# State-space token layer, multi-head attention and top-2 expert layer over chunks

A Trainium2 kernel in raw Bass, and a series of changes to it. Each change is traced through the code, then its result is given.

The kernel builds tokens from state-space parameters, holds them in `tok` as 16 tiles of 128 rows plus a class tile `CLS`, and runs attention over 8 chunks of two tiles with 16 heads each. Every engine has its own instruction stream in one block: the sync queue moves data, TensorE multiplies and transposes into the eight banks of `ps`, ScalarE takes exponentials and high parts, VectorE does maxima, normalisation, low parts and layer-norm statistics, and the pool engine fills constants and copies class columns. Named semaphores carry the ordering between the streams; most thresholds are linear in the chunk index `c` or the head index `j`, so each stream must raise a fixed number of counts per chunk. A final loop of 17 trips normalises each tile of `tok`, selects two experts per row and adds their output before the tiles are stored.

## The inputs

The reference program's inputs, by name, type and shape:

~~~text
x: float32 [8, 256, 64, 2]
cls_tok: float32 [1, 1, 512]
L0_tok_log_dt: float32 [256]
L0_tok_B_ri: float32 [256, 64, 2]
L0_tok_inv_A_real: float32 [256, 64]
L0_tok_A_imag: float32 [256, 64]
L0_attn_Wq: float32 [512, 512]
L0_attn_bq: float32 [512]
L0_attn_Wk: float32 [512, 512]
L0_attn_bk: float32 [512]
L0_attn_Wv: float32 [512, 512]
L0_attn_bv: float32 [512]
L0_attn_Wo: float32 [512, 512]
L0_attn_bo: float32 [512]
L0_attn_spiral_weight: float32 [16]
L0_attn_helix_rotation: float32 [512]
L0_ffn_router_w: float32 [512, 8]
L0_ffn_router_b: float32 [8]
L0_ffn_expert_w: float32 [8, 512, 512]
L0_ffn_expert_b: float32 [8, 512]
L0_ffn_out_w: float32 [512, 512]
L0_ffn_out_b: float32 [512]
~~~

## The kernel

This version passes the check below. Parts that the changes do not touch are left out, as marked.

~~~python
from contextlib import ExitStack
import concourse.bass as bass
from concourse import mybir
F32 = mybir.dt.float32
F32R = mybir.dt.float32r
ALU = mybir.AluOpType
ACT = mybir.ActivationFunctionType
AX_X = mybir.AxisListType.X
P = 128
BANK = 512
EPS = 1e-5
TWO_PI_HI = 6.28125
TWO_PI_LO = 0.0019353071795864769
PI_SAFE = 3.1415925
ROUND_MAGIC = 12582912.0
def vit_tower_kernel(nc, x, cls_tok, log_dt, B_ri, inv_A_real, A_imag, Wq, bq, Wk, bk, Wv, bv, Wo, bo,
                     spiral, rot, router_w, router_b, expert_w, expert_b, out_w, out_b, out):
    NB, NH_SSM, NS, _ = x.shape
    D = Wq.shape[0]
    NHEAD = spiral.shape[0]
    DH = D // NHEAD
    NE = router_w.shape[1]
    KC = D // P
    HPC = P // DH
    HALVES = NH_SSM // P
    BODY = HALVES * P
    KEYS = BODY + 1
    KPAD = KEYS + 1
    S2 = 2 * NS
    NA = 8
    NBP = D // NA
    NLOW = NBP // 2
    PIECE = 8
    TILES = NB * HALVES
    CLS = TILES
    HB = 16
    NHB = P // 2 // HB
    RESTACK = 16 * 2 * 4 * HPC
    assert S2 == P and NBP * NA == D and NB * NA == 64 and HALVES == 2 and DH == 32
    with ExitStack() as whole:
        def sb(scope, name, shape, dt=F32):
            return scope.enter_context(nc.sbuf_tensor(name, shape, dt))
        def sem(name):
            return whole.enter_context(nc.semaphore(name))
        ps = whole.enter_context(nc.psum_tensor("ps", [P, 8, BANK], F32))
# ... lines 46 to 98 left out
        u_sb = sb(at, "u_sb", [P, D])
        pclsT = sb(at, "pclsT", [P, BODY])
        pccT = sb(at, "pccT", [P, P])
        pcls = sb(at, "pcls", [P, HALVES, NHEAD])
        pc = sb(at, "pc", [NHEAD, KPAD])
        ptc = sb(at, "ptc", [P, HALVES, NHEAD])
        ocls = sb(at, "ocls", [P, KC, NB])
        negmax = sb(at, "negmax", [P, 4, HALVES])
        rowsum = sb(at, "rowsum", [P, 4, HALVES])
        rrec = sb(at, "rrec", [P, 4, HALVES])
        cstat = sb(at, "cstat", [NHEAD, 4])
        lnst = sb(at, "lnst", [P, HALVES, 6])
        lnmv = sb(at, "lnmv", [P, HALVES, 2])
        lnr = sb(at, "lnr", [P, 2, HALVES])
        mhalf = sb(at, "mhalf", [P, HALVES])
        ones = sb(at, "ones", [P, HALVES, HPC])
        qblk_hi = sb(at, "qblk_hi", [P, KC, P], F32R)
        qblk_lo = sb(at, "qblk_lo", [P, KC, P], F32R)
        late = ExitStack()
        prb = sb(late, "prb", [P, 4, HALVES, KPAD])
        pts = sb(late, "pts", [P, 8, HALVES, KPAD])
        late.close()
        setup = ExitStack()
# ... lines 122 to 149 left out
        psum_ = sb(ffn, "psum_", [P, 4])
        top8 = sb(ffn, "top8", [P, 8])
        idx8 = sb(ffn, "idx8", [P, 8], mybir.dt.uint32)
        idxf = sb(ffn, "idxf", [P, 2])
        gates = sb(ffn, "gates", [P, 2, NE])
        s = {}
        for n in ("c_cls ld_par ld_x0 ld_x1 ld_w0 ld_w1 ld_cls ld_rot ld_wv ld_bo c_ident c_ones c_fix c_mask "
                  "a_exp a_sin a_wsc a_whi a_tr a_so a_expc a_v a_hiT a_hiqk a_exps a_pt a_ot a_wvhi a_fin "
                  "d_par d_coef d_pow d_rl d_up d_lp d_wlo d_so d_rot d_ln d_x d_loT d_loqk d_max d_rc d_norm "
                  "d_scm d_scn d_ptc d_tck d_ot d_res d_qb d_wvlo d_vb d_u d_fin "
                  "p_coef p_pow p_pc p_ptc p_mask "
                  "t_w t_tr t_mm t_x t_qk t_v t_sc t_tc t_op t_s t_tp t_tck t_pv t_wv t_vb t_u t_fin "
                  "m_tok m_out "
                  "f_ld f_const f_d f_pow f_dx f_tx f_ax f_tr f_dl f_ae f_te f_dp f_ag f_dg f_tc f_ac f_to f_do").split():
            s[n] = sem(n)
        s_rq = [sem(f"m_restack{i}") for i in range(KC // 2)]
        s_row = [sem(f"m_row{i}") for i in range(2)]
        tok_dram = nc.dram_tensor("tok_dram", [HALVES, P, 64, NBP], F32).ap()
        block = whole.enter_context(nc.Block())
        bc = lambda ap, shape: ap.broadcast_to(shape)
        @block.sync
        def _(sp):
            whole.enter_context(nc.allow_non_contiguous_dma(reason="a few hundred words of parameters"))
            sp.dma_start(ldt[:, :], log_dt.rearrange("(f p) -> p f", p=P)).then_inc(s["ld_par"], 16)
            sp.dma_start(iar[:, :, :], inv_A_real.rearrange("(f p) n -> p f n", p=P)).then_inc(s["ld_par"], 16)
            sp.dma_start(aim[:, :, :], A_imag.rearrange("(f p) n -> p f n", p=P)).then_inc(s["ld_par"], 16)
            sp.dma_start(b_in[:, :, :, :], B_ri.rearrange("(f p) n r -> p f n r", p=P)).then_inc(s["ld_par"], 16)
            sp.dma_start(x_in[:, :, :, :], x[:, 0:P].rearrange("c p n r -> p c n r")).then_inc(s["ld_x0"], 16)
            sp.dma_start(rcol[:, 0, :], rot.rearrange("(k p) -> p k", p=P)).then_inc(s["ld_rot"], 16)
            for j in range(HPC):
                sp.dma_start(rcol[j * DH:(j + 1) * DH, 1, :],
                             spiral.rearrange("(k j) -> j k", j=HPC)[j:j + 1, :].broadcast_to([DH, KC])
                             ).then_inc(s["ld_rot"], 16)
            sp.dma_start(q_bias[:, :], bq.rearrange("(k p) -> p k", p=P)).then_inc(s["ld_rot"], 16)
            sp.dma_start(k_bias[:, :], bk.rearrange("(k p) -> p k", p=P)).then_inc(s["ld_rot"], 16)
            sp.dma_start(w_raw[:, 0, :, :], Wq.rearrange("(o p) i -> p o i", p=P)).then_inc(s["ld_w0"], 16)
            sp.dma_start(w_raw[:, 1, :, :], Wk.rearrange("(o p) i -> p o i", p=P)).then_inc(s["ld_w1"], 16)
            sp.dma_start(bv_col[:, :], bv.rearrange("(k p) -> p k", p=P)).then_inc(s["ld_rot"], 16)
            sp.wait_ge(s["c_cls"], 1)
            sp.dma_start(tok[0:NB, CLS, :], cls_tok[0, :, :].broadcast_to([NB, D])).then_inc(s["ld_cls"], 16)
            sp.wait_ge(s["p_coef"], 1)
            sp.dma_start(x_in[:, :, :, :], x[:, P:2 * P].rearrange("c p n r -> p c n r")).then_inc(s["ld_x1"], 16)
            for hf in range(HALVES):
                for hb in range(NHB):
                    n = hf * NHB + hb
# ... lines 195 to 199 left out
                for hp in range(2):
                    for c in range(NB):
                        r0 = hp * 64 + c * NA
                        sp.dma_start(
                            tok[hp * 64:hp * 64 + 64, c * HALVES + hf, :].rearrange("h (a b) -> h a b", a=NA),
                            tok_dram[hf, r0:r0 + NA, :, :].rearrange("a h b -> h a b")).then_inc(s["m_tok"], 16)
            sp.wait_ge(s["t_mm"], HALVES * NHB)
            sp.wait_ge(s["m_tok"], 16 * 2 * NB * HALVES)
            sp.dma_start(w_raw2[:, 0, :, :], Wv.rearrange("(o p) i -> p o i", p=P)).then_inc(s["ld_wv"], 16)
            sp.dma_start(w_raw2[:, 1, :, :], Wo.rearrange("(o p) i -> p o i", p=P)).then_inc(s["ld_wv"], 16)
            sp.dma_start(bo_row[:, :], bo.rearrange("(a d) -> a d", a=1)).then_inc(s["ld_bo"], 16)
            def restack(c, first):
                for pair in range(KC // 2):
                    k0 = 2 * pair
                    sp.wait_ge(s["d_loqk"], c * 2 * KC + 4 * pair + 4)
                    for src2, dst, n in (((q_hi, q_lo, q_hi, q_lo), q4, BODY), ((k_hi, k_hi, k_lo, k_lo), k4, KPAD)):
                        for r, src in enumerate(src2):
                            for j in range(HPC):
                                sp.dma_start(
                                    dst[r * DH:(r + 1) * DH, k0 * HPC + j:(k0 + 2) * HPC:HPC, 0:n].bitcast(F32),
                                    src[j * DH:(j + 1) * DH, k0:k0 + 2, 0:n].bitcast(F32)).then_inc(s_rq[pair], 16)
            restack(0, True)
            with sp.Fori(1, NB) as c:
# ... lines 223 to 230 left out
            for t in range(TILES + 1):
                sp.wait_ge(s["f_do"], t + 1)
                if t < TILES:
                    st = t % 2
                    sp.dma_start(out[t // 2, 1 + st * P:1 + st * P + P, :], tok[:, t, :]).then_inc(s["m_out"], 16)
                else:
                    sp.dma_start(out[:, 0, :], tok[0:NB, CLS, :]).then_inc(s["m_out"], 16)
            sp.wait_ge(s["m_out"], (TILES + 1) * 16)
        @block.gpsimd
        def _(pool):
            pool.memset(tok[:, CLS, :], 0.0).then_inc(s["c_cls"], 1)
            nc.gpsimd.memset(ident[:, :], 0.0).then_inc(s["c_ident"], 1)
            pool.wait_ge(s["c_ident"], 1)
            nc.gpsimd.affine_select(out=ident[:, :], in_=ident[:, :], compare_op=ALU.not_equal, fill=1.0, base=0,
                                    pattern=[[-1, P]], channel_multiplier=1).then_inc(s["c_ident"], 1)
            for hf in range(HALVES):
                pool.wait_ge(s["ld_x0" if hf == 0 else "ld_x1"], 16)
                if hf == 0:
                    pool.wait_ge(s["d_coef"], 1)
                else:
                    pool.wait_ge(s["d_lp"], NB)
                xr, xi = x_in[:, :, :, 0], x_in[:, :, :, 1]
                gr = bc(g[:, hf, 0, :].unsqueeze(1), [P, NB, NS])
                gi = bc(g[:, hf, 1, :].unsqueeze(1), [P, NB, NS])
                base = 6 * hf
                cr, cim = coef[:, :, 0, :], coef[:, :, 1, :]
                pool.tensor_tensor(ctmp[:, :, :], xi, gi, ALU.mult).then_inc(s["p_pow"], 1)
                pool.tensor_tensor(cr, xr, gr, ALU.mult).then_inc(s["p_pow"], 1)
                pool.wait_ge(s["p_pow"], base + 2)
                pool.tensor_tensor(cr, cr, ctmp[:, :, :], ALU.subtract).then_inc(s["p_pow"], 1)
                pool.wait_ge(s["p_pow"], base + 3)
                pool.tensor_tensor(ctmp[:, :, :], xi, gr, ALU.mult).then_inc(s["p_pow"], 1)
                pool.tensor_tensor(cim, xr, gi, ALU.mult).then_inc(s["p_pow"], 1)
                pool.wait_ge(s["p_pow"], base + 5)
                pool.tensor_tensor(cim, cim, ctmp[:, :, :], ALU.add).then_inc(s["p_pow"], 1)
                pool.wait_ge(s["p_pow"], base + 6)
                pool.tensor_copy(ctmp[:, 0, 0:1], ident[:, 0:1]).then_inc(s["p_coef"], 1)
            pool.wait_ge(s["t_mm"], HALVES * NHB)
            pool.wait_ge(s["m_tok"], 16 * 2 * NB * HALVES)
            pool.memset(mhalf[:, :], -0.5).then_inc(s["c_ones"], 1)
            pool.memset(ones[:, :, :], 1.0).then_inc(s["c_fix"], 1)
            pool.memset(mask[:, :, :], 1.0).then_inc(s["c_fix"], 1)
            pool.memset(pclsT[:, :], 0.0).then_inc(s["c_fix"], 1)
            pool.memset(pccT[:, :], 0.0).then_inc(s["c_fix"], 1)
            pool.memset(e16[:, :], 0.0).then_inc(s["c_fix"], 1)
            pool.memset(u_sb[:, :], 0.0).then_inc(s["c_fix"], 1)
            pool.wait_ge(s["c_fix"], 6)
            pool.affine_select(out=mask[:, :, :], in_=mask[:, :, :], compare_op=ALU.is_ge, fill=0.0, base=0,
                               pattern=[[P, KC], [-DH, P]], channel_multiplier=1).then_inc(s["p_mask"], 1)
            for t, n in ((pclsT, BODY), (pccT, P)):
                pool.affine_select(out=t[:, :], in_=t[:, :], compare_op=ALU.not_equal, fill=1.0, base=-NHEAD,
                                   pattern=[[0, n]], channel_multiplier=1).then_inc(s["c_ones"], 1)
            pool.memset(e16[:, NHEAD:NHEAD + 1], 1.0).then_inc(s["c_ones"], 1)
            pool.wait_ge(s["p_mask"], 1)
            pool.affine_select(out=mask[:, :, :], in_=mask[:, :, :], compare_op=ALU.is_ge, fill=0.0, base=DH - 1,
                               pattern=[[-P, KC], [DH, P]], channel_multiplier=-1).then_inc(s["c_mask"], 1)
            def ln_pow(n):
                pool.wait_ge(s["d_ln"], n * 5 + 5)
                pool.tensor_tensor(lnr[:, 1, :], lnr[:, 0, :], mhalf[:, :], ALU.pow).then_inc(s["p_pow"], 1)
            ln_pow(0)
            ln_pow(1)
            def keep_cls(c, j):
                pool.wait_ge(s["d_norm"], c * NHEAD + j + 1)
                column = prb[:, j % 4, :, BODY]
                pool.tensor_tensor(pcls[:, :, j], column, ones[:, :, 0], ALU.mult).then_inc(s["p_pc"], 1)
            def cls_cols(c, gr):
                if gr == 0:
                    pool.wait_ge(s["d_ptc"], c + 1)
                column = ptc[:, :, gr * HPC:(gr + 1) * HPC].rearrange("p t h -> p h t")
                pool.tensor_tensor(pts[:, (gr * HPC) % 8:(gr * HPC) % 8 + HPC, :, BODY], column, ones[:, :, :].rearrange("p t h -> p h t"), ALU.mult
                                   ).then_inc(s["p_ptc"], 1)
            def body(c, first, last):
                for j in range(NHEAD):
                    if j == 1:
                        if not first:
                            pool.wait_ge(s["t_tck"], c)
                    if j >= 1:
                        keep_cls(c, j - 1)
                    if j == 4:
                        if not first:
                            pool.wait_ge(s["t_pv"], c * KC)
                        cls_cols(c, 0)
                        cls_cols(c, 1)
                        if not last:
                            ln_pow(c + 2)
                    if j == 11:
                        pool.wait_ge(s["t_pv"], c * KC + 1)
                        cls_cols(c, 2)
                    if j == 15:
                        pool.wait_ge(s["t_pv"], c * KC + 2)
                        cls_cols(c, 3)
                keep_cls(c, NHEAD - 1)
# ... lines 323 to 335 left out
        def _(act):
            act.wait_ge(s["ld_par"], 64)
            act.activation(prm[:, 0, :, :], iar[:, :, :], ACT.Exp).then_inc(s["a_exp"], 1)
            act.activation(dt2[:, 0, :], ldt[:, :], ACT.Exp).then_inc(s["a_exp"], 1)
# ... lines 340 to 342 left out
            def w_scale(raw, scale):
                for o in range(KC):
                    act.activation(raw[:, o, :], raw[:, o, :], ACT.Copy, scale=scale[:, o:o + 1]
                                   ).then_inc(s["a_wsc"], 1)
            def w_hi(dst, sem_hi, sem_t, n, bank0):
                for ic in range(KC):
                    act.wait_ge(s[sem_t], n * KC + ic + 1)
                    act.activation(dst[:, ic, :], ps[:, bank0 + ic, :], ACT.Copy).then_inc(s[sem_hi], 1)
            act.wait_ge(s["ld_w0"], 16)
            act.wait_ge(s["d_rot"], 5)
            w_scale(w_raw[:, 0], q_scale)
            w_hi(wqT_hi, "a_whi", "t_w", 0, 4)
            act.wait_ge(s["ld_w1"], 16)
            w_scale(w_raw[:, 1], k_scale)
            w_hi(wkT_hi, "a_whi", "t_w", 1, 4)
            def turned(n, dst, col):
                act.wait_ge(s["t_tr"], n + 1)
                act.activation(dst[:, :, col:col + 4], ps[:, n % 4, :].rearrange("p (q h) -> p h q", q=4),
                               ACT.Copy).then_inc(s["a_tr"], 1)
# ... lines 362 to 378 left out
            def hi_xT(n, bank, st):
                act.wait_ge(s["t_x"], n + 1)
                act.activation(xT_hi[:, :, st * P:st * P + P], ps[:, bank, :].rearrange("p (k t) -> p k t", k=KC),
                               ACT.Copy).then_inc(s["a_hiT"], 1)
# ... lines 383 to 387 left out
            def hi_qk(c, m):
                dst, bias = (q_hi, q_bias) if m % 2 == 0 else (k_hi, k_bias)
                act.wait_ge(s["t_qk"], c * 2 * KC + m + 1)
                act.activation(dst[:, m // 2, :], ps[:, 6 + m % 2, 0:KPAD], ACT.Identity,
                               bias=bias[:, m // 2:m // 2 + 1]).then_inc(s["a_hiqk"], 1)
# ... lines 393 to 396 left out
            def exp_unit(c, j):
                act.wait_ge(s["d_max"], c * NHEAD + j + 1)
                for st in range(HALVES):
                    e = act.activation(prb[:, j % 4, st, 0:KEYS], ps[:, 2 * (j % 2) + st, 0:KEYS], ACT.Exp,
                                       bias=negmax[:, j % 4, st:st + 1], accum_out=rowsum[:, j % 4, st:st + 1])
                e.then_inc(s["a_exps"], 1)
            def keep_pt(c, j):
                act.wait_ge(s["t_tp"], c * NHEAD + j + 1)
                act.activation(pts[:, j % 8, :, 0:BODY], ps[:, 4, :].rearrange("p (t s) -> p t s", t=2),
                               ACT.Copy).then_inc(s["a_pt"], 1)
            def keep_v(c, st):
                act.wait_ge(s["t_v"], c * HALVES + st + 1)
                act.activation(v_sb[:, st, :], ps[:, 7, :], ACT.Copy).then_inc(s["a_v"], 1)
            def hi_ot(c, gr):
                act.wait_ge(s["t_pv"], c * KC + gr + 1)
                act.activation(oT_hi[:, gr, :], ps[:, 5, 0:BODY], ACT.Copy).then_inc(s["a_ot"], 1)
            def body(c, first, last):
                for j in range(NHEAD):
                    if j >= 4 or not first:
                        act.wait_ge(s["t_tp"], c * NHEAD + j - 3)
                        act.wait_ge(s["p_pc"], c * NHEAD + j - 3)
                    exp_unit(c, j)
                    if j >= 2:
                        if j == 2 and not first:
                            act.wait_ge(s["t_pv"], c * KC - 1)
                        if j == 10:
                            act.wait_ge(s["t_pv"], c * KC + 1)
                        if j == 14:
                            act.wait_ge(s["t_pv"], c * KC + 2)
                        keep_pt(c, j - 2)
                    elif not first:
                        keep_pt(c - 1, NHEAD - 2 + j)
                    if j == 0:
                        act.wait_ge(s["d_scm"], c + 1)
                        act.activation(pc[:, 0:KEYS], ps[0:NHEAD, 6, 0:KEYS], ACT.Exp, bias=cstat[:, 0:1],
                                       accum_out=cstat[:, 1:2]).then_inc(s["a_expc"], 1)
                    if j == 2:
                        if not first:
                            act.wait_ge(s["t_pv"], c * KC)
                        keep_v(c, 0)
                    if j == 3:
                        if not first:
                            hi_ot(c - 1, 3)
                        keep_v(c, 1)
                    if j == 7 and not last:
                        act.wait_ge(s["t_v"], (c + 1) * HALVES)
                        hi_xT((c + 1) * HALVES + 1, 6, 0)
                        hi_xT((c + 1) * HALVES + 2, 7, 1)
                    if j in (7, 11, 15):
                        if j == 7 and not first:
                            act.wait_ge(s["t_op"], c * HALVES)
                        hi_ot(c, (j - 7) // 4)
                    if j >= 8 and not last:
                        m = j - 8
                        if m % 4 == 0:
                            act.wait_ge(s_rq[m // 4], RESTACK * (c + 1))
                        if m == 0:
                            act.wait_ge(s["t_sc"], c + 1)
                        hi_qk(c + 1, m)
# ... lines 456 to 476 left out
        def _(dve):
            n_par = [0]
            def link(ins):
                n_par[0] += 1
                ins.then_inc(s["d_par"], 1)
                dve.wait_ge(s["d_par"], n_par[0])
            dve.wait_ge(s["ld_rot"], 16 * (4 + HPC))
            for i, (dst, shift) in enumerate(((2, 0.0), (3, 0.25))):
                t = prm[:, 7, 0, i * 16:i * 16 + KC]
# ... lines 486 to 503 left out
            for hf in range(HALVES):
                dve.tensor_scalar(e_[:, hf, :], e_[:, hf, :], dt2[:, 1, hf:hf + 1], None, ALU.mult).then_inc(s["d_par"], 1)
                dve.tensor_scalar(v_[:, hf, :], aim[:, hf, :], dt2[:, 1, hf:hf + 1], None, ALU.mult).then_inc(s["d_par"], 1)
            n_par[0] += 4
            dve.wait_ge(s["d_par"], n_par[0])
# ... lines 509 to 529 left out
            def w_lo(dst, hi, sem_hi, sem_lo, n, bank0):
                for ic in range(KC):
                    dve.wait_ge(s[sem_hi], n * KC + ic + 1)
                    dve.tensor_tensor(dst[:, ic, :], ps[:, bank0 + ic, :], hi[:, ic, :].bitcast(F32), ALU.subtract
                                      ).then_inc(s[sem_lo], 1)
            n_pow = [0]
            def step(ins):
                n_pow[0] += 1
                ins.then_inc(s["d_pow"], 1)
                dve.wait_ge(s["d_pow"], n_pow[0])
# ... lines 540 to 596 left out
            def ln(n, tiles, rows):
                for i, t in enumerate(tiles):
                    dve.bn_stats(lnst[0:rows, i, :], tok[0:rows, t, :]).then_inc(s["d_ln"], 1)
                for i in range(2):
                    dve.wait_ge(s["d_ln"], n * 5 + 2)
                    dve.bn_aggr(lnmv[0:rows, i, :], lnst[0:rows, i, :]).then_inc(s["d_ln"], 1)
                dve.wait_ge(s["d_ln"], n * 5 + 4)
                dve.tensor_scalar(lnr[0:rows, 0, :], lnmv[0:rows, :, 1], EPS, None, ALU.add).then_inc(s["d_ln"], 1)
            def ln_apply(n, tiles, rows):
                dve.wait_ge(s["p_pow"], 12 + n + 1)
                for i, t in enumerate(tiles):
                    dve.tensor_scalar(xhat[0:rows, i, :], tok[0:rows, t, :], lnmv[0:rows, i, 0:1],
                                      lnr[0:rows, 1, i:i + 1], ALU.subtract, ALU.mult).then_inc(s["d_x"], 1)
            dve.wait_ge(s["ld_cls"], 16)
            dve.memset(lnr[:, 0, :], 1.0).then_inc(s["d_qb"], 1)
            dve.wait_ge(s["d_qb"], 1)
# ... lines 613 to 617 left out
            def lo_xT(n, bank, st):
                dve.wait_ge(s["a_hiT"], n + 1)
                dve.tensor_tensor(xT_lo[:, :, st * P:st * P + P], ps[:, bank, :].rearrange("p (k t) -> p k t", k=KC),
                                  xT_hi[:, :, st * P:st * P + P].bitcast(F32), ALU.subtract).then_inc(s["d_loT"], 1)
            dve.wait_ge(s["a_hiT"], 1)
            dve.tensor_tensor(xT_lo[:, :, BODY:KPAD],
                              ps[:, 7, 0:KC * NB].rearrange("p (k t) -> p k t", k=KC)[:, :, 0:2],
                              xT_hi[:, :, BODY:KPAD].bitcast(F32), ALU.subtract).then_inc(s["d_loT"], 1)
            lo_xT(1, 6, 0)
            lo_xT(2, 7, 1)
            def lo_qk(c, m):
                dst, hi, bias = (q_lo, q_hi, q_bias) if m % 2 == 0 else (k_lo, k_hi, k_bias)
                dve.wait_ge(s["a_hiqk"], c * 2 * KC + m + 1)
                dve.scalar_tensor_tensor(out=dst[:, m // 2, :], in0=ps[:, 6 + m % 2, 0:KPAD],
                                         scalar=bias[:, m // 2:m // 2 + 1], in1=hi[:, m // 2, :].bitcast(F32),
                                         op0=ALU.add, op1=ALU.subtract).then_inc(s["d_loqk"], 1)
            for m in range(2 * KC):
                lo_qk(0, m)
            dve.wait_ge(s["c_mask"], 1)
            dve.wait_ge(s["d_loqk"], 2 * KC)
            for ci in range(KC):
                dve.tensor_scalar(qblk_hi[:, ci, :], mask[:, ci, :], q_hi[:, ci, BODY:BODY + 1].bitcast(F32), None,
                                  ALU.mult).then_inc(s["d_qb"], 1)
                dve.tensor_scalar(qblk_lo[:, ci, :], mask[:, ci, :], q_lo[:, ci, BODY:BODY + 1].bitcast(F32), None,
                                  ALU.mult).then_inc(s["d_qb"], 1)
            for i, (dst, hi) in enumerate(((wvT_lo, wvT_hi), (woT_lo, woT_hi))):
                w_lo(dst, hi, "a_wvhi", "d_wvlo", i, 0)
            dve.wait_ge(s["t_vb"], 1)
            for ci in range(KC):
                dve.tensor_scalar(vblk[:, ci, :], mask[:, ci, 0:32], ps[:, 4, 2 * ci:2 * ci + 1], None, ALU.mult
                                  ).then_inc(s["d_vb"], 1)
            dve.wait_ge(s["d_vb"], KC)
            dve.tensor_copy(vblk[:, :, NHEAD:NHEAD + 1], bv_col[:, :].unsqueeze(2)).then_inc(s["d_vb"], 1)
            dve.wait_ge(s["t_u"], 1)
            dve.wait_ge(s["c_fix"], 6)
            dve.tensor_copy(u_sb[0:32, :], ps[0:32, 5, :]).then_inc(s["d_u"], 1)
            dve.wait_ge(s["c_ones"], 4)
            def top(c, j):
                dve.wait_ge(s["t_s"], c * NHEAD + j + 1)
                dve.tensor_reduce(negmax[:, j % 4, :], ps[:, 2 * (j % 2):2 * (j % 2) + 2, 0:KEYS], AX_X, ALU.max,
                                  negate=True).then_inc(s["d_max"], 1)
            def norm(c, j):
# ... lines 660 to 662 left out
                for st in range(HALVES):
                    e = dve.tensor_scalar(prb[:, j % 4, st, 0:KEYS], prb[:, j % 4, st, 0:KEYS],
                                          rrec[:, j % 4, st:st + 1], None, ALU.mult)
                e.then_inc(s["d_norm"], 1)
            def lo_ot(c, gr):
                dve.wait_ge(s["a_ot"], c * KC + gr + 1)
                dve.tensor_tensor(oT_lo[:, gr, :], ps[:, 5, 0:BODY], oT_hi[:, gr, :].bitcast(F32), ALU.subtract)
                dve.tensor_copy(ocls[:, gr, bass.ds(c, 1)], ps[:, 5, BODY:BODY + 1]).then_inc(s["d_ot"], 1)
            def residual(c, st, bank):
                dve.wait_ge(s["t_op"], c * HALVES + st + 1)
                t = tok[:, c * HALVES + st, :]
                dve.tensor_tensor(t, ps[:, bank, :], t, ALU.add).then_inc(s["d_res"], 1)
            def tck_copy(c):
                dve.wait_ge(s["t_tck"], c + 1)
                dve.tensor_copy(pclsT[0:NHEAD, :], ps[0:NHEAD, 4, 0:BODY]).then_inc(s["d_tck"], 1)
            def body(c, first, last):
                for j in range(NHEAD):
                    top(c, j)
                    if j >= 1:
                        norm(c, j - 1)
                    elif not first:
                        norm(c - 1, NHEAD - 1)
                    if j == 0:
                        dve.wait_ge(s["t_sc"], c + 1)
                        dve.tensor_reduce(cstat[:, 0:1], ps[0:NHEAD, 6, 0:KEYS], AX_X, ALU.max, negate=True
                                          ).then_inc(s["d_scm"], 1)
                    if j == 1:
                        dve.wait_ge(s["a_expc"], c + 1)
                        dve.reciprocal(cstat[:, 2:3], cstat[:, 1:2]).then_inc(s["d_scn"], 1)
                        dve.wait_ge(s["d_scn"], 3 * c + 1)
                        dve.tensor_scalar(pc[:, 0:KEYS], pc[:, 0:KEYS], cstat[:, 2:3], None, ALU.mult
                                          ).then_inc(s["d_scn"], 1)
                        dve.wait_ge(s["d_scn"], 3 * c + 2)
                        dve.tensor_copy(pccT[0:NHEAD, bass.ds(c, 1)], pc[:, BODY:BODY + 1]).then_inc(s["d_scn"], 1)
                    if j == 2 and not first:
                        if True:
                            dve.wait_ge(s["t_op"], (c - 1) * HALVES)
                        tck_copy(c - 1)
                    if j == 3:
                        if not first:
                            lo_ot(c - 1, 3)
                        if not last:
                            for i in range(2):
                                dve.bn_stats(lnst[:, i, :], tok[:, (c + 1) * HALVES + i, :]).then_inc(s["d_ln"], 1)
                        dve.wait_ge(s["t_tc"], c + 1)
                        if not first:
                            dve.wait_ge(s["p_ptc"], c * KC)
                        if not last:
                            dve.wait_ge(s["d_ln"], c * 5 + 12)
                        dve.tensor_copy(ptc[:, :, :], ps[:, 6, 0:2 * NHEAD].rearrange("p (t h) -> p t h", t=2)
                                        ).then_inc(s["d_ptc"], 1)
                        if not last:
                            for i in range(2):
                                dve.bn_aggr(lnmv[:, i, :], lnst[:, i, :]).then_inc(s["d_ln"], 1)
                            dve.wait_ge(s["d_ln"], c * 5 + 14)
                            dve.tensor_scalar(lnr[:, 0, :], lnmv[:, :, 1], EPS, None, ALU.add).then_inc(s["d_ln"], 1)
                    if j == 5:
                        if not first:
                            residual(c - 1, 0, 6)
                        if not last:
                            dve.wait_ge(s["p_pow"], c + 15)
                            for i in range(2):
                                dve.tensor_scalar(xhat[:, i, :],
                                                  tok[:, (c + 1) * HALVES + i, :],
                                                  lnmv[:, i, 0:1], lnr[:, 1, i:i + 1], ALU.subtract, ALU.mult
                                                  ).then_inc(s["d_x"], 1)
                    if j == 6 and not first:
                        residual(c - 1, 1, 7)
                    if j == 7 and not last:
                        lo_xT((c + 1) * HALVES + 1, 6, 0)
                        lo_xT((c + 1) * HALVES + 2, 7, 1)
                    if j in (7, 11, 15):
                        lo_ot(c, (j - 7) // 4)
                    if j >= 8 and not last:
                        lo_qk(c + 1, j - 8)
# ... lines 738 to 756 left out
            dve.wait_ge(s["t_fin"], 1)
            dve.tensor_tensor(tok[0:NB, CLS, :], ps[0:NB, 6, :], tok[0:NB, CLS, :], ALU.add).then_inc(s["d_fin"], 1)
            dve.wait_ge(s["d_fin"], 1)
            dve.wait_ge(s["f_const"], 2)
            dve.wait_ge(s["f_ld"], 16 * 6)
            with dve.Fori(0, TILES + 1) as t:
                dve.bn_stats(st2[:, :], tok[:, t, :]).then_inc(s["f_d"], 1)
                dve.wait_ge(s["f_d"], t * 3 + 1)
                dve.memset(idxf[:, :], 0.0)
                dve.bn_aggr(mv2[:, :], st2[:, :]).then_inc(s["f_d"], 1)
                dve.wait_ge(s["f_d"], t * 3 + 2)
                dve.tensor_scalar(rs2[:, 0:1], mv2[:, 1:2], EPS, None, ALU.add).then_inc(s["f_d"], 1)
                dve.wait_ge(s["f_pow"], t + 1)
                dve.tensor_scalar(xn[:, :], tok[:, t, :], mv2[:, 0:1], rs2[:, 1:2], ALU.subtract, ALU.mult).then_inc(s["f_dx"], 1)
                dve.tensor_tensor(tok[:, t, :], tok[:, t, :], ob[:, :], ALU.add).then_inc(s["f_dx"], 1)
                dve.wait_ge(s["f_tr"], t + 1)
                dve.tensor_tensor(lg[:, :], ps[:, 1, 0:NE], rb[:, :], ALU.add).then_inc(s["f_dl"], 1)
                dve.wait_ge(s["f_dl"], t * 8 + 1)
                dve.tensor_reduce(psum_[:, 0:1], lg[:, :], AX_X, ALU.max, negate=True).then_inc(s["f_dl"], 1)
                dve.wait_ge(s["f_ae"], t + 1)
                dve.reciprocal(psum_[:, 2:3], psum_[:, 1:2]).then_inc(s["f_dl"], 1)
                dve.wait_ge(s["f_dl"], t * 8 + 3)
                dve.tensor_scalar(probs[:, :], probs[:, :], psum_[:, 2:3], None, ALU.mult).then_inc(s["f_dl"], 1)
                dve.wait_ge(s["f_dl"], t * 8 + 4)
                dve.memset(idxf[:, :], 0.0)
                dve.max(top8[:, :], probs[:, :]).then_inc(s["f_dl"], 1)
                dve.wait_ge(s["f_dl"], t * 8 + 5)
                dve.memset(idxf[:, :], 0.0)
                dve.max_index(idx8[:, :], top8[:, :], probs[:, :]).then_inc(s["f_dl"], 1)
                dve.tensor_tensor(psum_[:, 3:4], top8[:, 0:1], top8[:, 1:2], ALU.add).then_inc(s["f_dl"], 1)
                dve.wait_ge(s["f_dl"], t * 8 + 7)
                dve.reciprocal(psum_[:, 2:3], psum_[:, 3:4]).then_inc(s["f_dl"], 1)
                dve.wait_ge(s["f_dl"], t * 8 + 8)
                dve.tensor_scalar(top8[:, 0:2], top8[:, 0:2], psum_[:, 2:3], None, ALU.mult).then_inc(s["f_dg"], 1)
                dve.tensor_copy(idxf[:, :], idx8[:, 0:2]).then_inc(s["f_dg"], 1)
                dve.wait_ge(s["f_dg"], t * 13 + 2)
                for i in range(2):
                    dve.tensor_scalar(gates[:, i, :], iota[:, :], idxf[:, i:i + 1], top8[:, i:i + 1], ALU.is_equal,
                                      ALU.mult).then_inc(s["f_dg"], 1)
                dve.wait_ge(s["f_dg"], t * 13 + 4)
                dve.tensor_tensor(gates[:, 0, :], gates[:, 0, :], gates[:, 1, :], ALU.add).then_inc(s["f_dg"], 1)
                dve.wait_ge(s["f_dg"], t * 13 + 5)
                def combine(e):
                    dve.wait_ge(s["f_ag"], t * NE + e + 1)
                    if e == 0:
                        dve.tensor_scalar(comb[:, :], act_out[:, 0, :], gates[:, 0, 0:1], None, ALU.mult).then_inc(s["f_dg"], 1)
                    else:
                        dve.wait_ge(s["f_dg"], t * 13 + 5 + e)
# ... lines 805 to 812 left out
                dve.wait_ge(s["f_to"], t + 1)
                dve.tensor_tensor(tok[:, t, :], ps[:, 5, :], tok[:, t, :], ALU.add).then_inc(s["f_do"], 1)
        @block.tensor
        def _(pe):
            pe.wait_ge(s["c_ident"], 2)
            def w_turn(raw, sem_t, bank0):
                for ic in range(KC):
                    for o in range(KC):
                        mm = pe.transpose(ps[:, bank0 + ic, o * P:(o + 1) * P], raw[:, o, ic * P:(ic + 1) * P], ident[:, :])
                    mm.then_inc(s[sem_t], 1)
# ... lines 823 to 865 left out
            def split3(out_ap, lhs, rhs, start, stop, skip=False):
                (lh, ll), (rh, rl) = lhs, rhs
                for i, (a, b) in enumerate(((lh, rh), (ll, rh), (lh, rl))):
                    mm = pe.matmul(out_ap, a, b, start=start and i == 0, stop=stop and i == 2, skip_group_check=skip)
                return mm
            def x_turn(n, bank, i, rows):
                pe.wait_ge(s["d_x"], 2 * ((n + 1) // 2) + i + 1 if isinstance(n, int) and n == 0 else n + 2)
                w = rows
                for k in range(KC):
                    mm = pe.transpose(ps[:, bank, k * w:(k + 1) * w], xhat[0:rows, i, k * P:(k + 1) * P],
                                      ident[0:rows, 0:rows])
                mm.then_inc(s["t_x"], 1)
# ... lines 878 to 891 left out
            def qk_wait(c, m):
                if m == 0:
                    pe.wait_ge(s["d_loT"], c * HALVES + 3)
                elif m >= 2:
                    pe.wait_ge(s["d_loqk"], c * 2 * KC + m - 1)
            for m in range(2 * KC):
                qk_wait(0, m)
                qk(0, m)
            pe.wait_ge(s["ld_wv"], 32)
            for i in range(2):
                if i == 1:
# ... lines 903 to 912 left out
            pe.wait_ge(s["d_vb"], KC + 1)
            pe.wait_ge(s["c_ones"], 4)
            pe.wait_ge(s["ld_bo"], 16)
            for ci in range(KC):
                for part in (woT_hi, woT_lo):
# ... lines 918 to 920 left out
            def scores(c, j):
                if j % (2 * HPC) == 0:
                    pe.wait_ge(s_rq[j // (2 * HPC)], RESTACK * (c + 1))
                for st in range(HALVES):
                    mm = pe.matmul(ps[:, 2 * (j % 2) + st, 0:KPAD], q4[:, j, st * P:st * P + P], k4[:, j, :],
                                   start=True, stop=True)
                mm.then_inc(s["t_s"], 1)
            def turn_p(c, j):
                pe.wait_ge(s["d_norm"], c * NHEAD + j + 1)
                for tt in range(HALVES):
                    for st in range(HALVES):
                        mm = pe.transpose(ps[:, 4, tt * BODY + st * P:tt * BODY + (st + 1) * P],
                                          prb[:, j % 4, st, tt * P:(tt + 1) * P], ident[:, :])
                mm.then_inc(s["t_tp"], 1)
            def pv(c, gr):
                pe.wait_ge(s["a_pt"], c * NHEAD + (gr + 1) * HPC)
                pe.wait_ge(s["p_ptc"], c * KC + gr + 1)
                for tt in range(HALVES):
                    for j in range(HPC):
                        h = gr * HPC + j
                        mm = pe.matmul(ps[j * DH:(j + 1) * DH, 5, 0:KEYS], v_sb[:, tt, h * DH:(h + 1) * DH],
                                       pts[:, h % 8, tt, 0:KEYS], start=(tt == 0), stop=(tt == HALVES - 1))
                mm.then_inc(s["t_pv"], 1)
            def cls_scores(c):
                for ci in range(KC):
                    mm = split3(ps[:, 6, 0:KPAD], (qblk_hi[:, ci, :], qblk_lo[:, ci, :]),
                                (k_hi[:, ci, :], k_lo[:, ci, :]), ci == 0, ci == KC - 1)
                mm.then_inc(s["t_sc"], 1)
            def cls_turn(c):
                for tt in range(HALVES):
                    mm = pe.transpose(ps[:, 6, tt * NHEAD:(tt + 1) * NHEAD], pc[:, tt * P:(tt + 1) * P],
                                      ident[0:NHEAD, 0:NHEAD])
                mm.then_inc(s["t_tc"], 1)
            def values(c, st):
                for ic in range(KC):
                    w = slice(st * P, (st + 1) * P)
                    mm = split3(ps[:, 7, :], (xT_hi[:, ic, w], xT_lo[:, ic, w]),
                                (wvT_hi[:, ic, :], wvT_lo[:, ic, :]), ic == 0, ic == KC - 1)
                mm.then_inc(s["t_v"], 1)
            def key_turn(c):
                pe.wait_ge(s["p_pc"], (c + 1) * NHEAD)
                pe.wait_ge(s["a_pt"], (c + 1) * NHEAD)
                for st in range(HALVES):
                    mm = pe.transpose(ps[0:NHEAD, 4, st * P:(st + 1) * P], pcls[:, st, :], ident[:, :])
                mm.then_inc(s["t_tck"], 1)
            def project(c, st, bank):
# ... lines 967 to 972 left out
            def body(c, first, last):
                for j in range(NHEAD):
# ... lines 975 to 1000 left out
                    if j == 2 and not first:
                        pe.wait_ge(s["d_ot"], c * KC - 1)
                        pv(c - 1, 3)
                    if j == 3:
                        pe.wait_ge(s["d_scn"], 3 * c + 3)
                        pe.wait_ge(s["a_expc"], c + 1)
                        pe.wait_ge(s["a_v"], c * HALVES + 1)
                        values(c, 1)
                        cls_turn(c)
                    if j == 4 and not first:
                        pe.wait_ge(s["d_tck"], c)
                        pe.wait_ge(s["d_ot"], c * KC)
                        pe.wait_ge(s["d_ptc"], c + 1)
                        project(c - 1, 0, 6)
                    if j == 5 and not first:
# ... lines 1016 to 1040 left out
            def x_turn2(c, i, bank):
                for k in range(KC):
                    mm = pe.transpose(ps[:, bank, k * P:(k + 1) * P], xhat[:, i, k * P:(k + 1) * P], ident[:, :])
                mm.then_inc(s["t_x"], 1)
# ... lines 1045 to 1092 left out
_INS = ['x', 'cls_tok', 'L0_tok_log_dt', 'L0_tok_B_ri', 'L0_tok_inv_A_real', 'L0_tok_A_imag', 'L0_attn_Wq',
# ... lines 1094 to 1096 left out
_OUTS = [((8, 257, 512), 'float32')]
def kernel(**inputs):
# ... lines 1099 to 1104 left out
    for name in _INS:
        a = _np.ascontiguousarray(inputs[name])
        arrays[f"in_{name}_dram"] = a
        args.append(nc.dram_tensor(f"in_{name}_dram", a.shape, _mybir.dt.from_np(a.dtype), kind="ExternalInput").ap())
    for i, (shape, dtype) in enumerate(_OUTS):
        dt = _mybir.dt.from_np(_np.dtype(dtype))
        args.append(nc.dram_tensor(f"out_{i}_dram", shape, dt, kind="ExternalOutput").ap())
# ... lines 1112 to 1116 left out
~~~

## The check

Each version is built for the chip and then run in the instruction-level simulator with its race detector on. The run must end, and the outputs must be finite and agree with the reference within bounds. A version can fail by a data race (a PSUM bank conflict among them), a semaphore race, a deadlock, NaN or inf, wrong values, a read of memory that it has not written, or a refusal by the build. The simulator fills memory that was never written with NaN and refuses most reads of bytes that still belong to an earlier tile.

## Change 1, to the kernel above

~~~diff
--- before.py
+++ after.py
@@ -274,7 +274,7 @@
             pool.memset(pccT[:, :], 0.0).then_inc(s["c_fix"], 1)
             pool.memset(e16[:, :], 0.0).then_inc(s["c_fix"], 1)
             pool.memset(u_sb[:, :], 0.0).then_inc(s["c_fix"], 1)
-            pool.wait_ge(s["c_fix"], 6)
+            pool.wait_ge(s["c_fix"], 5)
             pool.affine_select(out=mask[:, :, :], in_=mask[:, :, :], compare_op=ALU.is_ge, fill=0.0, base=0,
                                pattern=[[P, KC], [-DH, P]], channel_multiplier=1).then_inc(s["p_mask"], 1)
             for t, n in ((pclsT, BODY), (pccT, P)):
@@ -291,14 +291,13 @@
             ln_pow(1)
             def keep_cls(c, j):
                 pool.wait_ge(s["d_norm"], c * NHEAD + j + 1)
-                column = prb[:, j % 4, :, BODY]
-                pool.tensor_tensor(pcls[:, :, j], column, ones[:, :, 0], ALU.mult).then_inc(s["p_pc"], 1)
+                pool.tensor_copy(pcls[:, :, j], prb[:, j % 4, :, BODY]).then_inc(s["p_pc"], 1)
             def cls_cols(c, gr):
                 if gr == 0:
                     pool.wait_ge(s["d_ptc"], c + 1)
-                column = ptc[:, :, gr * HPC:(gr + 1) * HPC].rearrange("p t h -> p h t")
-                pool.tensor_tensor(pts[:, (gr * HPC) % 8:(gr * HPC) % 8 + HPC, :, BODY], column, ones[:, :, :].rearrange("p t h -> p h t"), ALU.mult
-                                   ).then_inc(s["p_ptc"], 1)
+                pool.tensor_copy(pts[:, (gr * HPC) % 8:(gr * HPC) % 8 + HPC, :, BODY],
+                                 ptc[:, :, gr * HPC:(gr + 1) * HPC].rearrange("p t h -> p h t")
+                                 ).then_inc(s["p_ptc"], 1)
             def body(c, first, last):
                 for j in range(NHEAD):
                     if j == 1:
~~~

The change lowers the pool's `c_fix` wait from 6 to 5 and replaces the multiplications by `ones` in `keep_cls` and `cls_cols` with `tensor_copy`. Two things are to be checked: whether `c_fix` at 5 covers every memset whose buffer the pool rewrites next, and whether the copies put the same elements in `pcls` and `pts` with unchanged `p_pc` and `p_ptc` counts.

Six memsets raise `c_fix`, in the order `ones`, `mask`, `pclsT`, `pccT`, `e16`, `u_sb`. The Trainium skill's page "GPSIMD Engine Reference" states that a core starts an instruction once its share of the one before is finished, and that an instruction completes when all eight cores are done. The counts therefore arrive in that order, and 5 means everything through `e16`. The lines behind the wait rewrite `mask`, `pclsT`, `pccT` and one column of `e16`, all covered. Only `u_sb` may be open, and its vector writer keeps `dve.wait_ge(s["c_fix"], 6)`, which six memsets still reach.

`pcls[:, :, j]` and `prb[:, j % 4, :, BODY]` are both [128, 2]. The `pts` slice is [128, 4, 2], and the [128, 2, 4] slice of `ptc` takes that shape under `"p t h -> p h t"`. All are F32 and the former factor was 1.0, so the same elements land. Each copy carries one increment: `p_pc` rises by 16 a chunk and `p_ptc` by 4, which `(c + 1) * NHEAD` and `c * KC + gr + 1` count on.

Verdict: it passes the check.

Result: the version passed the check.

## Change 2, to the kernel above

~~~diff
--- before.py
+++ after.py
@@ -701,17 +701,16 @@
                     if j == 3:
                         if not first:
                             lo_ot(c - 1, 3)
-                        if not last:
-                            for i in range(2):
-                                dve.bn_stats(lnst[:, i, :], tok[:, (c + 1) * HALVES + i, :]).then_inc(s["d_ln"], 1)
                         dve.wait_ge(s["t_tc"], c + 1)
                         if not first:
                             dve.wait_ge(s["p_ptc"], c * KC)
-                        if not last:
-                            dve.wait_ge(s["d_ln"], c * 5 + 12)
                         dve.tensor_copy(ptc[:, :, :], ps[:, 6, 0:2 * NHEAD].rearrange("p (t h) -> p t h", t=2)
                                         ).then_inc(s["d_ptc"], 1)
                         if not last:
+                            c1 = c + 1
+                            for i in range(2):
+                                dve.bn_stats(lnst[:, i, :], tok[:, c1 * HALVES + i, :]).then_inc(s["d_ln"], 1)
+                            dve.wait_ge(s["d_ln"], c * 5 + 12)
                             for i in range(2):
                                 dve.bn_aggr(lnmv[:, i, :], lnst[:, i, :]).then_inc(s["d_ln"], 1)
                             dve.wait_ge(s["d_ln"], c * 5 + 14)
~~~

The change moves the two `bn_stats` for the next chunk, with their `d_ln` wait, from before the `ptc` copy to after it. Two things are to be checked: whether the `d_ln` wait at `c * 5 + 12` still ensures that `lnst` is complete before `bn_aggr`, and whether the `ptc` copy is still ordered after `cls_turn` and the last reads of `ptc`.

Chunk c starts with `d_ln` at 10 + 5c: 10 from the opening rounds, which `ln_pow(0)` and `ln_pow(1)` await at 5 and 10, and five per earlier chunk. The moved pair raises it to 5c + 12. `dve.wait_ge(s["d_ln"], c * 5 + 12)` still stands between the pair and `bn_aggr`, so both rows of `lnst` are written before they are read. The pair's overwrite is ordered too: the earlier chunk, or for chunk 0 the last opening round, waited for 5(c - 1) + 14, which counts both its `bn_aggr` reads. `c1 * HALVES + i` names the same tiles as before.

The `ptc` copy keeps `dve.wait_ge(s["t_tc"], c + 1)` ahead of it, and `cls_turn` raises `t_tc` on its second transpose into bank 6. For later chunks `dve.wait_ge(s["p_ptc"], c * KC)` counts the four `cls_cols` reads of each earlier chunk, so the old `ptc` is no longer needed. The copy takes nothing from `lnst`, and the `EPS` addition still brings the chunk to 5c + 15, which `ln_pow(c + 2)` awaits.

Verdict: it passes the check.

Result: the version passed the check.

## Change 3, on top of change 1

~~~diff
--- before.py
+++ after.py
@@ -167,6 +167,8 @@
         tok_dram = nc.dram_tensor("tok_dram", [HALVES, P, 64, NBP], F32).ap()
         block = whole.enter_context(nc.Block())
         bc = lambda ap, shape: ap.broadcast_to(shape)
+        def settle(engine):
+            engine.wait_ge(s["c_ident"], 2)
         @block.sync
         def _(sp):
             whole.enter_context(nc.allow_non_contiguous_dma(reason="a few hundred words of parameters"))
@@ -211,7 +213,10 @@
             def restack(c, first):
                 for pair in range(KC // 2):
                     k0 = 2 * pair
+                    if not first:
+                        sp.wait_ge(s["t_s"], (c - 1) * NHEAD + (pair + 1) * 2 * HPC)
                     sp.wait_ge(s["d_loqk"], c * 2 * KC + 4 * pair + 4)
+                    settle(sp)
                     for src2, dst, n in (((q_hi, q_lo, q_hi, q_lo), q4, BODY), ((k_hi, k_hi, k_lo, k_lo), k4, KPAD)):
                         for r, src in enumerate(src2):
                             for j in range(HPC):
@@ -268,7 +273,6 @@
             pool.wait_ge(s["t_mm"], HALVES * NHB)
             pool.wait_ge(s["m_tok"], 16 * 2 * NB * HALVES)
             pool.memset(mhalf[:, :], -0.5).then_inc(s["c_ones"], 1)
-            pool.memset(ones[:, :, :], 1.0).then_inc(s["c_fix"], 1)
             pool.memset(mask[:, :, :], 1.0).then_inc(s["c_fix"], 1)
             pool.memset(pclsT[:, :], 0.0).then_inc(s["c_fix"], 1)
             pool.memset(pccT[:, :], 0.0).then_inc(s["c_fix"], 1)
@@ -291,10 +295,12 @@
             ln_pow(1)
             def keep_cls(c, j):
                 pool.wait_ge(s["d_norm"], c * NHEAD + j + 1)
+                settle(pool)
                 pool.tensor_copy(pcls[:, :, j], prb[:, j % 4, :, BODY]).then_inc(s["p_pc"], 1)
             def cls_cols(c, gr):
                 if gr == 0:
                     pool.wait_ge(s["d_ptc"], c + 1)
+                settle(pool)
                 pool.tensor_copy(pts[:, (gr * HPC) % 8:(gr * HPC) % 8 + HPC, :, BODY],
                                  ptc[:, :, gr * HPC:(gr + 1) * HPC].rearrange("p t h -> p h t")
                                  ).then_inc(s["p_ptc"], 1)
@@ -648,7 +654,7 @@
             dve.wait_ge(s["d_vb"], KC)
             dve.tensor_copy(vblk[:, :, NHEAD:NHEAD + 1], bv_col[:, :].unsqueeze(2)).then_inc(s["d_vb"], 1)
             dve.wait_ge(s["t_u"], 1)
-            dve.wait_ge(s["c_fix"], 6)
+            dve.wait_ge(s["c_fix"], 5)
             dve.tensor_copy(u_sb[0:32, :], ps[0:32, 5, :]).then_inc(s["d_u"], 1)
             dve.wait_ge(s["c_ones"], 4)
             def top(c, j):
@@ -946,6 +952,7 @@
                                 (k_hi[:, ci, :], k_lo[:, ci, :]), ci == 0, ci == KC - 1)
                 mm.then_inc(s["t_sc"], 1)
             def cls_turn(c):
+                settle(pe)
                 for tt in range(HALVES):
                     mm = pe.transpose(ps[:, 6, tt * NHEAD:(tt + 1) * NHEAD], pc[:, tt * P:(tt + 1) * P],
                                       ident[0:NHEAD, 0:NHEAD])
@@ -1003,9 +1010,9 @@
                     if j == 3:
                         pe.wait_ge(s["d_scn"], 3 * c + 3)
                         pe.wait_ge(s["a_expc"], c + 1)
+                        cls_turn(c)
                         pe.wait_ge(s["a_v"], c * HALVES + 1)
                         values(c, 1)
-                        cls_turn(c)
                     if j == 4 and not first:
                         pe.wait_ge(s["d_tck"], c)
                         pe.wait_ge(s["d_ot"], c * KC)
~~~

The change drops the `ones` memset, lowers the vector `c_fix` wait to 5, adds `settle` and `t_s` waits, and issues `cls_turn` before `values`. Two things are to be checked: whether bank 6 of `ps` is free and `pc` complete when `cls_turn` runs, and whether the `t_s` count `restack` awaits is reached without those scores depending on that restack.

`cls_turn(c)` writes columns 0 to 31 of bank 6. That bank held `cls_scores(c)`, read by the `cstat` reduction, which raises `d_scm`, and by the `pc` exponential, which awaits `d_scm` and raises `a_expc`. `pe.wait_ge(s["a_expc"], c + 1)` follows both reads, and `pe.wait_ge(s["d_scn"], 3 * c + 3)` follows the scaling of `pc`. Both still precede `cls_turn`. The `a_v` wait it now passes guards bank 7, which `values` writes. Bank 6 is free and `pc` complete.

In `restack(c)`, pair 0 rewrites heads 0 to 7 and pair 1 heads 8 to 15, awaiting `t_s` at 16(c - 1) + 8 and + 16. Those counts come from `scores(c - 1, j)`, which waits for `RESTACK * c`, the preceding restack. The following `d_loqk` wait already implies them: `lo_qk(c, 3)` and `lo_qk(c, 7)` are issued behind `top(c - 1, 11)` and `top(c - 1, 15)`, which await 12 and 16 scores of that chunk. No circle forms.

Five memsets now raise `c_fix`, matching both waits at 5, and `settle` needs only the two `ident` increments made at the pool's start.

Verdict: it passes the check.

Result: the version passed the check.

## Change 4, on top of change 1

~~~diff
--- before.py
+++ after.py
@@ -111,7 +111,6 @@
         lnmv = sb(at, "lnmv", [P, HALVES, 2])
         lnr = sb(at, "lnr", [P, 2, HALVES])
         mhalf = sb(at, "mhalf", [P, HALVES])
-        ones = sb(at, "ones", [P, HALVES, HPC])
         qblk_hi = sb(at, "qblk_hi", [P, KC, P], F32R)
         qblk_lo = sb(at, "qblk_lo", [P, KC, P], F32R)
         late = ExitStack()
@@ -153,7 +152,7 @@
         idxf = sb(ffn, "idxf", [P, 2])
         gates = sb(ffn, "gates", [P, 2, NE])
         s = {}
-        for n in ("c_cls ld_par ld_x0 ld_x1 ld_w0 ld_w1 ld_cls ld_rot ld_wv ld_bo c_ident c_ones c_fix c_mask "
+        for n in ("ld_par ld_x0 ld_x1 ld_w0 ld_w1 ld_cls ld_rot ld_wv ld_bo c_ident c_ones c_fix c_mask "
                   "a_exp a_sin a_wsc a_whi a_tr a_so a_expc a_v a_hiT a_hiqk a_exps a_pt a_ot a_wvhi a_fin "
                   "d_par d_coef d_pow d_rl d_up d_lp d_wlo d_so d_rot d_ln d_x d_loT d_loqk d_max d_rc d_norm "
                   "d_scm d_scn d_ptc d_tck d_ot d_res d_qb d_wvlo d_vb d_u d_fin "
@@ -167,6 +166,8 @@
         tok_dram = nc.dram_tensor("tok_dram", [HALVES, P, 64, NBP], F32).ap()
         block = whole.enter_context(nc.Block())
         bc = lambda ap, shape: ap.broadcast_to(shape)
+        def front_uses(c):
+            return None
         @block.sync
         def _(sp):
             whole.enter_context(nc.allow_non_contiguous_dma(reason="a few hundred words of parameters"))
@@ -185,7 +186,6 @@
             sp.dma_start(w_raw[:, 0, :, :], Wq.rearrange("(o p) i -> p o i", p=P)).then_inc(s["ld_w0"], 16)
             sp.dma_start(w_raw[:, 1, :, :], Wk.rearrange("(o p) i -> p o i", p=P)).then_inc(s["ld_w1"], 16)
             sp.dma_start(bv_col[:, :], bv.rearrange("(k p) -> p k", p=P)).then_inc(s["ld_rot"], 16)
-            sp.wait_ge(s["c_cls"], 1)
             sp.dma_start(tok[0:NB, CLS, :], cls_tok[0, :, :].broadcast_to([NB, D])).then_inc(s["ld_cls"], 16)
             sp.wait_ge(s["p_coef"], 1)
             sp.dma_start(x_in[:, :, :, :], x[:, P:2 * P].rearrange("c p n r -> p c n r")).then_inc(s["ld_x1"], 16)
@@ -211,6 +211,8 @@
             def restack(c, first):
                 for pair in range(KC // 2):
                     k0 = 2 * pair
+                    if not first:
+                        sp.wait_ge(s["t_s"], (c - 1) * NHEAD + (pair + 1) * 2 * HPC)
                     sp.wait_ge(s["d_loqk"], c * 2 * KC + 4 * pair + 4)
                     for src2, dst, n in (((q_hi, q_lo, q_hi, q_lo), q4, BODY), ((k_hi, k_hi, k_lo, k_lo), k4, KPAD)):
                         for r, src in enumerate(src2):
@@ -238,7 +240,6 @@
             sp.wait_ge(s["m_out"], (TILES + 1) * 16)
         @block.gpsimd
         def _(pool):
-            pool.memset(tok[:, CLS, :], 0.0).then_inc(s["c_cls"], 1)
             nc.gpsimd.memset(ident[:, :], 0.0).then_inc(s["c_ident"], 1)
             pool.wait_ge(s["c_ident"], 1)
             nc.gpsimd.affine_select(out=ident[:, :], in_=ident[:, :], compare_op=ALU.not_equal, fill=1.0, base=0,
@@ -268,7 +269,6 @@
             pool.wait_ge(s["t_mm"], HALVES * NHB)
             pool.wait_ge(s["m_tok"], 16 * 2 * NB * HALVES)
             pool.memset(mhalf[:, :], -0.5).then_inc(s["c_ones"], 1)
-            pool.memset(ones[:, :, :], 1.0).then_inc(s["c_fix"], 1)
             pool.memset(mask[:, :, :], 1.0).then_inc(s["c_fix"], 1)
             pool.memset(pclsT[:, :], 0.0).then_inc(s["c_fix"], 1)
             pool.memset(pccT[:, :], 0.0).then_inc(s["c_fix"], 1)
@@ -648,7 +648,7 @@
             dve.wait_ge(s["d_vb"], KC)
             dve.tensor_copy(vblk[:, :, NHEAD:NHEAD + 1], bv_col[:, :].unsqueeze(2)).then_inc(s["d_vb"], 1)
             dve.wait_ge(s["t_u"], 1)
-            dve.wait_ge(s["c_fix"], 6)
+            dve.wait_ge(s["c_fix"], 5)
             dve.tensor_copy(u_sb[0:32, :], ps[0:32, 5, :]).then_inc(s["d_u"], 1)
             dve.wait_ge(s["c_ones"], 4)
             def top(c, j):
@@ -700,17 +700,16 @@
                     if j == 3:
                         if not first:
                             lo_ot(c - 1, 3)
-                        if not last:
-                            for i in range(2):
-                                dve.bn_stats(lnst[:, i, :], tok[:, (c + 1) * HALVES + i, :]).then_inc(s["d_ln"], 1)
                         dve.wait_ge(s["t_tc"], c + 1)
                         if not first:
                             dve.wait_ge(s["p_ptc"], c * KC)
-                        if not last:
-                            dve.wait_ge(s["d_ln"], c * 5 + 12)
                         dve.tensor_copy(ptc[:, :, :], ps[:, 6, 0:2 * NHEAD].rearrange("p (t h) -> p t h", t=2)
                                         ).then_inc(s["d_ptc"], 1)
                         if not last:
+                            c1 = c + 1
+                            for i in range(2):
+                                dve.bn_stats(lnst[:, i, :], tok[:, c1 * HALVES + i, :]).then_inc(s["d_ln"], 1)
+                            dve.wait_ge(s["d_ln"], c * 5 + 12)
                             for i in range(2):
                                 dve.bn_aggr(lnmv[:, i, :], lnst[:, i, :]).then_inc(s["d_ln"], 1)
                             dve.wait_ge(s["d_ln"], c * 5 + 14)
@@ -761,7 +760,6 @@
             with dve.Fori(0, TILES + 1) as t:
                 dve.bn_stats(st2[:, :], tok[:, t, :]).then_inc(s["f_d"], 1)
                 dve.wait_ge(s["f_d"], t * 3 + 1)
-                dve.memset(idxf[:, :], 0.0)
                 dve.bn_aggr(mv2[:, :], st2[:, :]).then_inc(s["f_d"], 1)
                 dve.wait_ge(s["f_d"], t * 3 + 2)
                 dve.tensor_scalar(rs2[:, 0:1], mv2[:, 1:2], EPS, None, ALU.add).then_inc(s["f_d"], 1)
@@ -777,10 +775,8 @@
                 dve.wait_ge(s["f_dl"], t * 8 + 3)
                 dve.tensor_scalar(probs[:, :], probs[:, :], psum_[:, 2:3], None, ALU.mult).then_inc(s["f_dl"], 1)
                 dve.wait_ge(s["f_dl"], t * 8 + 4)
-                dve.memset(idxf[:, :], 0.0)
                 dve.max(top8[:, :], probs[:, :]).then_inc(s["f_dl"], 1)
                 dve.wait_ge(s["f_dl"], t * 8 + 5)
-                dve.memset(idxf[:, :], 0.0)
                 dve.max_index(idx8[:, :], top8[:, :], probs[:, :]).then_inc(s["f_dl"], 1)
                 dve.tensor_tensor(psum_[:, 3:4], top8[:, 0:1], top8[:, 1:2], ALU.add).then_inc(s["f_dl"], 1)
                 dve.wait_ge(s["f_dl"], t * 8 + 7)
@@ -1003,9 +999,9 @@
                     if j == 3:
                         pe.wait_ge(s["d_scn"], 3 * c + 3)
                         pe.wait_ge(s["a_expc"], c + 1)
+                        cls_turn(c)
                         pe.wait_ge(s["a_v"], c * HALVES + 1)
                         values(c, 1)
-                        cls_turn(c)
                     if j == 4 and not first:
                         pe.wait_ge(s["d_tck"], c)
                         pe.wait_ge(s["d_ot"], c * KC)
~~~

The change removes `ones`, the class-tile memset with `c_cls`, and three `idxf` memsets, adds a `t_s` wait, and reorders `bn_stats` and `cls_turn`. Two things are to be checked: whether every row of `tok[:, CLS, :]` that the final loop reads has been written, and whether the `f_d` and `f_dl` waits alone order the steps that the `idxf` memsets stood between.

`CLS` equals `TILES`, which is 16. The sync queue loads `tok[0:NB, CLS, :]`, eight rows, and the `d_fin` addition later writes the same `tok[0:NB, CLS, :]`. The `tok_dram` loads and `residual` address tile `c * HALVES` plus 0 or 1, at most 15. The deleted `pool.memset(tok[:, CLS, :], 0.0)` was what filled all 128 rows of tile 16. The final loop is `dve.Fori(0, TILES + 1)`, and its first instruction, `dve.bn_stats(st2[:, :], tok[:, t, :])`, takes every partition. At t = 16 it reads rows 8 to 127, which hold nothing written; the loop's own writes of `tok[:, t, :]` come after that read.

The `idxf` memsets carried no increment, and `idxf` is filled whole by `dve.tensor_copy(idxf[:, :], idx8[:, 0:2])` before its use. `bn_aggr` still waits for `f_d` at `t * 3 + 1`, `max` for the fourth `f_dl` step (the scaled `probs`), and `max_index` for the fifth (`max`). Those steps stay ordered, so the break is the class tile: the statistics instruction reads a partly unwritten `tok`.

Verdict: it reads memory that it has not written, or goes out of bounds.

Result: the version read memory that it had not written, or went out of bounds.

~~~text
RuntimeError: Attempt to read data for sbuf tensor tok (id: 7) accessed memory that's partially uninitialized
~~~

## Change 5, to the kernel above

~~~diff
--- before.py
+++ after.py
@@ -185,7 +185,6 @@
             sp.dma_start(w_raw[:, 0, :, :], Wq.rearrange("(o p) i -> p o i", p=P)).then_inc(s["ld_w0"], 16)
             sp.dma_start(w_raw[:, 1, :, :], Wk.rearrange("(o p) i -> p o i", p=P)).then_inc(s["ld_w1"], 16)
             sp.dma_start(bv_col[:, :], bv.rearrange("(k p) -> p k", p=P)).then_inc(s["ld_rot"], 16)
-            sp.wait_ge(s["c_cls"], 1)
             sp.dma_start(tok[0:NB, CLS, :], cls_tok[0, :, :].broadcast_to([NB, D])).then_inc(s["ld_cls"], 16)
             sp.wait_ge(s["p_coef"], 1)
             sp.dma_start(x_in[:, :, :, :], x[:, P:2 * P].rearrange("c p n r -> p c n r")).then_inc(s["ld_x1"], 16)
@@ -211,6 +210,8 @@
             def restack(c, first):
                 for pair in range(KC // 2):
                     k0 = 2 * pair
+                    if not first:
+                        sp.wait_ge(s["t_s"], (c - 1) * NHEAD + (pair + 1) * 2 * HPC)
                     sp.wait_ge(s["d_loqk"], c * 2 * KC + 4 * pair + 4)
                     for src2, dst, n in (((q_hi, q_lo, q_hi, q_lo), q4, BODY), ((k_hi, k_hi, k_lo, k_lo), k4, KPAD)):
                         for r, src in enumerate(src2):
~~~

The change removes the sync queue's `c_cls` wait before the `cls_tok` load and adds a `t_s` wait to `restack` for later chunks. Two things are to be checked: whether the pool's memset of `tok[:, CLS, :]` is ordered before the load into `tok[0:NB, CLS, :]`, and whether the awaited `t_s` count covers the scores that read the rewritten `q4` and `k4` slices.

The pool's first instruction, `pool.memset(tok[:, CLS, :], 0.0)`, writes all 128 rows of the class tile and raises `c_cls`. The sync queue's load writes `tok[0:NB, CLS, :]`, rows 0 to 7 of the same tile. With the `c_cls` wait deleted, the sync stream holds only `dma_start` calls from its beginning down to this load; its first wait, `p_coef`, comes after it. The two writers sit on different streams with no semaphore between them. `dve.wait_ge(s["ld_cls"], 16)` orders a reader behind the load and says nothing about the memset. Either write may land last, and a late memset would zero the class token on a chip as well.

In `restack(c)`, pair 0 rewrites heads 0 to 7 of `q4` and `k4`, pair 1 heads 8 to 15. `scores` raises `t_s` once per head, 16 a chunk, so 16(c - 1) + 8 and 16(c - 1) + 16 cover the chunk c - 1 reads of those heads. That wait is right, but it lies after the opening loads and cannot order the overlapping writes of `tok`.

Verdict: it fails with a data race.

Result: the version failed with a data race.

~~~text
RaceCondition: Single-core race (core 0)
WRITE(tok) without proper synchronization with prior op WRITE(tok) which is Pool instruction #5, but this WRITE is only synchronized with Pool instructions through #4. The current op is SDMA packets on HWDGE queue of SP (qSPDynamicHW) engines 0,1,2,3,4,5,6,7 (#15 on engine 0).
Prior Instruction I-328 :  PL Memset out=[dt.float32@tok_set+8192:[[8704, 128], [1, 512]]] mode=Const constant=0  update:S[c_cls]++1
Current Instruction I-67 :  SP DMACopy out=[dt.float32@tok_set+8192:[[8704, 8], [1, 512]]] in=[dt.float32@in_cls_tok_dram_set:[[0, 8], [1, 512]]] queue=qSPDynamicHW mode=Copy oob_is_err=True cce_op=AluOpType.bypass single_packet=False ant_dge_precooked=True  update:S[ld_cls]+=16
~~~
